# A change to a kernel

A Trainium2 kernel in Tile. Each change is traced through the code before it is run; then its result is given, and at the end why.

## The kernel

This version passes the check below. Parts that the changes do not touch are left out, as marked.

~~~python
import math
from contextlib import ExitStack
import concourse.bass as bass
import concourse.tile as tile
from concourse import mybir
from concourse.masks import make_identity
from concourse._compat import with_exitstack
F32 = mybir.dt.float32
I32 = mybir.dt.int32
AF = mybir.ActivationFunctionType
ALU = mybir.AluOpType
AX = mybir.AxisListType
PSUM = bass.MemoryType.PSUM
# ... lines 14 to 17 left out
P = 128
G = 4
T = G * P
H = 8
class Weights:
    def __init__(self, tc, const, a):
        self.tc, self.nc, self.const, self.a = tc, tc.nc, const, a
        self.queue = tc.nc.scalar
    def tile(self, shape, name, dtype=F32):
        return self.const.tile(shape, dtype, tag=name, name=name)
    def w(self, name, t=None):
        w = self.a[name]
        if t is None:
            t = self.tile([P, w.shape[0] // P, w.shape[1]], "w_" + name)
        self.nc.sync.dma_start(t, w.rearrange("(c p) n -> p c n", p=P))
        return t
    def col(self, name):
        v = self.a[name]
        t = self.tile([P, v.shape[0] // P], "c_" + name)
        with self.nc.allow_non_contiguous_dma(reason="a bias vector as columns"):
            self.queue.dma_start(t, v.rearrange("(c p) -> p c", p=P))
        return t
    def row(self, name, first=None, t=None):
        v = self.a[name]
        n = 1
        for s in v.shape:
            n *= s
        n = first or n
        if t is None:
            t = self.tile([P, n], "r_" + name)
        self.queue.dma_start(
            t, bass.AP(tensor=v.tensor, offset=v.offset, ap=[[0, P], [1, n]])
        )
        return t
    def row_sum(self, n1, n2, t=None):
        r1, r2 = self.row(n1), self.row(n2, t=t)
        self.nc.gpsimd.tensor_add(r1, r1, r2)
        return r1
    def constants(self):
        nc = self.nc
        self.ident = self.tile([P, P], "ident")
        make_identity(nc, self.ident)
        self.ones = self.tile([P, P // 4], "ones")
        nc.vector.memset(self.ones, 1.0)
        self.eps = self.tile([P, 1], "eps")
        nc.vector.memset(self.eps, EPS)
        self.lo = self.tile([P, 1], "lo")
        nc.vector.memset(self.lo, LO)
        self.none = self.tile([1, 1], "none")
        self.mhalf = self.tile([P, G], "mhalf")
        nc.vector.memset(self.mhalf, -0.5)
    def columns(self, wt, arow, scr, name):
        nch, d = wt.shape[1], wt.shape[2]
        wa = self.tile([P, nch, 2], "wa_" + name)
        for c in range(nch):
            for s in range(2):
                self.nc.vector.scalar_tensor_tensor(
                    scr, wt[:, c, :], 1.0, arow[:, s * d : (s + 1) * d],
# ... lines 76 to 78 left out
def over(r, n=G):
    return r[:, None, :].to_broadcast([P, n, r.shape[1]])
def flat(t):
    return t.rearrange("p b d -> p (b d)")
def fast_pass(ctx, tc, a, out):
    nc = tc.nc
    x, xT, adjT = a["x"], a["xT"], a["adjT"]
    TOK, D = x.shape
    NG = TOK // T
    NCH = D // P
    DH = D // H
    HC = P // DH
    FF = a["L0_gnn_W1"].shape[1]
    NF = FF // P
    SCALE = 1.0 / math.sqrt(DH)
    const = ctx.enter_context(tc.tile_pool(name="const", bufs=1))
    io = ctx.enter_context(tc.tile_pool(name="io", bufs=4))
    w2p = ctx.enter_context(tc.tile_pool(name="work", bufs=2))
    w3p = ctx.enter_context(tc.tile_pool(name="work3", bufs=3))
    w1p = ctx.enter_context(tc.tile_pool(name="work1", bufs=1))
# ... lines 99 to 105 stand in the diff
        xt = (w2p if g == 1 else w1p).tile(
            [P, NCH, T], F32, tag="yT" if g == 1 else "xT", name=f"xT_{g}"
        )
        nc.sync.dma_start(
            xt, xT[:, g * T : (g + 1) * T].rearrange("(c p) t -> p c t", p=P)
        )
        return xt
    def load_rest(g):
        ad = w3p.tile([P, G, P], I32, tag="adj", name=f"adj_{g}")
        nc.sync.dma_start(ad, adjT[:, g * G : (g + 1) * G, :])
        xr = io.tile([P, G, D], F32, tag="x", name=f"x_{g}")
        nc.sync.dma_start(
            xr, x[g * T : (g + 1) * T, :].rearrange("(b p) d -> p b d", p=P)
        )
        return ad, xr
    def entered(g):
# ... lines 122 to 143 stand in the diff
        n = math.prod(shape)
# ... lines 145 to 165 stand in the diff
    g1r = k.row("L0_gnn_g1")
    be1b2 = k.row_sum("L0_gnn_beta1", "L0_gnn_b2", cut(D))
    second = entered(1)
    w2 = forms("L0_gnn_W2")
    NU = D + 4
    gw = flat(w1p.tile([P, G, NU], F32, tag="wh", name="gw"))[:, : 2 * NCH * D].rearrange(
        "p (i c n) -> p i c n", i=2, c=NCH
    )
    ga = flat(w1p.tile([P, G, D + 2], F32, tag="yh", name="ga"))[:, : 4 * D].rearrange(
        "p (i n) -> p i n", i=2
    )
    for i in range(2):
        k.w(f"L1_gnn_W{i + 1}", gw[:, i])
        k.row(f"L1_gnn_a{i + 1}", t=ga[:, i])
    g2c, be2c = k.col("L0_gnn_g2"), k.col("L0_gnn_beta2")
    g2r, be2r = k.row("L0_gnn_g2"), k.row("L0_gnn_beta2")
    u1, c1 = forms("L1_gnn_w_ff1"), k.col("L1_gnn_b_ff1")
    u2 = forms("L1_gnn_w_ff2")
    h1c, he1c = k.col("L1_gnn_g_ln1"), k.col("L1_gnn_b_ln1")
    h1r = k.row("L1_gnn_g_ln1")
    he1c2 = k.row_sum("L1_gnn_b_ln1", "L1_gnn_b_ff2", cut(D))
    h2r, he2r = k.row("L1_gnn_g_ln2"), k.row("L1_gnn_b_ln2")
    def mm_tile(name):
        return ps_s.tile([P, T], F32, tag="s", name=name)
    wu = k.tile([P, NCH, NU], "wu")
    def graph_weights():
        scr = small2.tile([P, 2, P], F32, tag="x22", name="gscr")
        wa1 = k.columns(gw[:, 0], ga[:, 0], flat(scr), "1")
# ... lines 194 to 200 stand in the diff
            pt = mm_tile(f"pgt_{m}")
            for c in range(NCH):
                nc.tensor.transpose(
                    pt[:, c * P : (c + 1) * P], gw[:, 0, c, m * P : (m + 1) * P], k.ident
                )
            nc.scalar.copy(gw1T[:, m, :], pt[:, :D])
        yield
        for m in range(NCH):
            pu = mm_tile(f"pgw_{m}")
            for cols, rhs in ((slice(0, D), gw[:, 1]), (slice(D, D + 2), wa2)):
                for c in range(NCH):
                    nc.tensor.matmul(
                        pu[:, cols], gw1T[:, c, m * P : (m + 1) * P], rhs[:, c, :],
                        start=(c == 0), stop=(c == NCH - 1),
                    )
            nc.scalar.copy(wu[:, m, : D + 2], pu[:, : D + 2])
        nc.vector.tensor_copy(wu[:, :, D + 2 :], wa1)
        yield
    c_adj = k.tile([P, NG], "c_adj")
    c_att = k.tile([P, 2, NG, 2], "c_att")
    c_gat = k.tile([P, NG, 2, G], "c_gat")
    c_out = k.tile([P, NG, G, 2], "c_out")
    seeded = ps_1.tile([P, T], F32, tag="fb", name="seeded")
    def transposed(y, gc, bc, n):
        yT = w2p.tile([P, NCH, T], F32, tag="yT", name="yT_" + n)
        for c in range(NCH):
            pt = ps_s.tile([P, T], F32, tag="s", name=f"pt_{n}_{c}")
# ... lines 228 to 231 left out
            nc.scalar.activation(
                yT[:, c, :], pt, AF.Identity, bias=bc[:, c : c + 1], scale=gc[:, c : c + 1]
# ... lines 234 to 237 left out
    def variances(S, i, bs):
        if ("mv", i) not in S:
            S["mv", i] = (
                c_out[:, S["g"]] if i == 3
                else small.tile([P, G, 2], F32, tag="mv", name=f"mv_{i}_{S['g']}")
            )
        st = small.tile([P, 2, 6], F32, tag="st", name=f"st_{i}_{S['g']}_{bs.start}")
        for b in range(bs.start, bs.stop):
            nc.vector.bn_stats(st[:, b % 2, :], S["x"][:, b, :])
        for b in range(bs.start, bs.stop):
            nc.vector.bn_aggr(S["mv", i][:, b, :], st[:, b % 2, :])
    def added(S, i, p, po):
        x = flat(S["x"][:, pair(p), :])
        nc.vector.tensor_add(x, po, x)
        variances(S, i, pair(p))
    def root(S, i, bs=slice(0, G)):
        n = f"{i}_{S['g']}_{bs.start}"
# ... lines 255 to 257 left out
    def normed(S, i, bs=slice(0, G)):
        x, mv, rs = S["x"], S["mv", i], S["rs", i]
        scalar = i < 3 or bs.stop - bs.start < G
        if scalar:
            sh = small.tile([P, G], F32, tag="sh", name=f"sh_{i}_{S['g']}_{bs.start}")
# ... lines 263 to 265 left out
        for b in range(bs.start, bs.stop):
            if scalar:
                nc.scalar.activation(
                    x[:, b, :], x[:, b, :], AF.Identity, bias=sh[:, b : b + 1],
# ... lines 270 to 278 left out
    def scaled(S, i, step, ps=range(G // 2)):
        for p in ps:
            x = S["x"][:, pair(p)]
            op = (nc.vector.tensor_mul, nc.vector.tensor_add)[step]
            op(x, x, over(rows[i][step], 2))
    def norm(S, i):
        root(S, i)
        yield
        normed(S, i)
        yield
        for step in range(2):
            scaled(S, i, step)
            yield
    TH = T // 2
    def turned(S, i):
        n = f"{i}_{S['g']}"
        S["xT", i + 1] = yT = transposed(S["x"], *cols[i], n)
        if i == 1:
            return
        S["yS", i + 1] = ys = w1p.tile([P, 4, TH], F32, tag="yS", name="yS_" + n)
        a11, a21, a12, a22 = (yT[:, c, h * TH : (h + 1) * TH] for c in range(2) for h in range(2))
        nc.vector.tensor_sub(ys[:, 2], a11, a21)
        nc.vector.tensor_add(ys[:, 0], a21, a22)
        nc.vector.tensor_sub(ys[:, 1], a22, ys[:, 2])
        nc.vector.tensor_sub(ys[:, 3], a12, ys[:, 1])
    def ffn(S, i, wa, ba, func, wb_):
        n = f"{i}_{S['g']}"
        yT, ys, x = S["xT", i], S["yS", i], S["x"]
        a11, _, a12, a22 = (yT[:, c, h * TH : (h + 1) * TH] for c in range(2) for h in range(2))
        s1, s2, s3, s4 = (ys[:, m] for m in range(4))
# ... lines 309 to 312 left out
        def product(bank, form, m, r, start=False):
            for s in range(2):
                f = 2 * r + s
                nc.tensor.matmul(
                    bank[:, s * TH : (s + 1) * TH], wa[:, form, 0, f * P : (f + 1) * P], m,
                    start=start and s == 0, stop=True, skip_group_check=True,
                )
        def product2(bank, form, m, start=False):
            for s in range(2):
                for f in range(NF // 2):
                    nc.tensor.matmul(
                        bank[:, s * P : (s + 1) * P], m[:, f, s * P : (s + 1) * P],
                        wb_[:, form, f, :], start=start and s + f == 0, stop=True,
                        skip_group_check=True,
                    )
        def hidden(k2, h, r=None):
            f0, f1 = (0, NF // 2) if r is None else (2 * r, 2 * r + 2)
            return hT[:, k2 * NF // 2 + f0 : k2 * NF // 2 + f1, h * TH : (h + 1) * TH]
        def activated(src, r, k2, h):
            o = hidden(k2, h, r)
            for s in range(2):
                f = k2 * NF // 2 + 2 * r + s
                nc.scalar.activation(
                    o[:, s], o[:, s] if src is None else src[:, s * TH : (s + 1) * TH], func,
                    bias=ba[:, f : f + 1],
# ... lines 338 to 340 left out
        def begun(r):
            pa = ps_1.tile([P, T], F32, tag="fa", name=f"ph1_{n}_{r}")
            product(pa, B11, a11, r, True)
            return pa
        pa = begun(0)
        nc.scalar.copy(seeded, pa)
        yield
        for r in range(RN):
            rs = slice(2 * r, 2 * r + 2)
            pe = ps_1.tile([P, T], F32, tag="fe", name=f"ph7_{n}_{r}")
            product(pe, T3, s3, r, True)
            p7 = w1p.tile([P, T], F32, tag="p7", name=f"p7_{n}_{r}")
            nc.scalar.copy(p7, pe)
            yield
            product(seeded, T2, s2, r)
            p16 = w1p.tile([P, T], F32, tag="p16", name=f"p16_{n}_{r}")
            nc.scalar.copy(p16, seeded)
            yield
            product(pa, B21, a12, r)
            activated(pa, r, 0, 0)
            yield
            product(seeded, T1, s1, r)
            nc.vector.tensor_add(hidden(1, 1, r), halves(seeded), halves(p7))
            activated(None, r, 1, 1)
            yield
            product(pe, T4, a22, r)
            nc.vector.tensor_add(hidden(0, 1, r), halves(pe), halves(p16))
# ... lines 368 to 372 left out
            product(seeded, B22, s4, r)
# ... lines 374 to 377 left out
            if r + 1 < RN:
                nc.scalar.copy(seeded, pa)
            yield
        def quarter(q, k2):
            return x[:, pair(q), k2 * P : (k2 + 1) * P]
        def bank(t):
            return t[:, : 2 * P].rearrange("p (b d) -> p b d", b=2)
        def part(name):
            return small2.tile([P, 2, P], F32, tag=name, name=f"{name}_{n}")
        pa = ps_1.tile([P, T], F32, tag="fa", name=f"po1_{n}")
        product2(pa, B11, hidden(0, 0), True)
        nc.scalar.copy(seeded[:, : 2 * P], pa[:, : 2 * P])
        yield
        pe = ps_1.tile([P, T], F32, tag="fe", name=f"po7_{n}")
        product2(pe, T3, h3, True)
        x22 = part("x22")
        nc.vector.tensor_add(x22, bank(pe), quarter(1, 1))
        yield
        product2(seeded, T2, h2)
        x21 = part("x21")
        nc.vector.tensor_add(x21, bank(seeded), quarter(1, 0))
        yield
        product2(pa, B21, hidden(1, 0))
        nc.vector.tensor_add(quarter(0, 0), bank(pa), quarter(0, 0))
        yield
        product2(seeded, T1, hidden(0, 1))
        nc.vector.tensor_add(quarter(1, 1), bank(seeded), x22)
# ... lines 405 to 408 left out
        product2(pe, T4, hidden(1, 1))
        nc.vector.tensor_add(quarter(1, 0), bank(pe), x21)
        variances(S, i, pair(1))
        yield
        product2(seeded, B22, hidden(1, 0))
        nc.vector.tensor_add(quarter(0, 1), bank(seeded), quarter(0, 1))
# ... lines 415 to 417 left out
    def first_ffn(S):
        yield from ffn(S, 1, w1, b1, AF.Gelu, w2)
    def second_ffn(S):
        yield from ffn(S, 3, u1, c1, AF.Relu, u2)
    def table(func):
        nc.scalar.activation(k.none, k.eps[:1], func)
    gelu, exp = lambda: table(AF.Gelu), lambda: table(AF.Exp)
    def in_order(*steps):
        for s in steps:
            if callable(s):
                s()
                continue
            gen, n = s if isinstance(s, tuple) else (s, 1)
            for _ in range(n):
                next(gen, None)
    def prepared(S):
# ... lines 434 to 471 stand in the diff
                for s in range(HC):
                    rs = slice(s * DH, (s + 1) * DH)
                    nc.tensor.matmul(
                        pss[s][:, u, c, :], kT[rs, c, bs], qT[rs, c, bs],
                        start=True, stop=True,
                    )
# ... lines 478 to 483 stand in the diff
        )
        for s in range(HC):
            nc.vector.tensor_mul(
                pm[:, s], S["e", p][:, s],
                S["ad"][:, pair(p), None, :].to_broadcast([P, 2, NCH, P]),
            )
    def sums(S, p):
        e, pm = S["e", p], S["pm", p]
# ... lines 492 to 503 stand in the diff
                        d0 = r * D + c * P + s * DH
                        nc.tensor.matmul(
                            pav[s * DH : (s + 1) * DH, u, c, :],
# ... lines 507 to 512 stand in the diff
            rd, pden, AF.Identity, accum_out=c_att[:, 1, g, p : p + 1]
        )
        nc.scalar.activation(
            pden, pden, AF.Relu, bias=k.lo, scale=-1.0, accum_out=c_att[:, 0, g, p : p + 1]
        )
        yield
        nc.vector.reciprocal(rd[:, 0], rd[:, 0])
        yield
        nc.vector.reciprocal(rd[:, 1], rd[:, 1])
        for u in range(2):
            bs = slice((2 * p + u) * P, (2 * p + u + 1) * P)
            nc.vector.tensor_mul(oT[:, :, bs], pav[:, u], rd[:, u])
        yield
# ... lines 526 to 538 stand in the diff
                for c in range(NCH):
                    nc.tensor.matmul(
                        po[:, s * D : (s + 1) * D], oT[:, c, b * P : (b + 1) * P], wo[:, c, :],
# ... lines 542 to 547 stand in the diff
        if direct:
            for b in range(G):
                nc.tensor.matmul(
                    pr[:, b * P : (b + 1) * P], columns[:, b : b + 1].to_broadcast([P, P]), k.ident,
                    start=True, stop=True,
                )
            return pr.rearrange("p (b i) -> p b i", b=G)
# ... lines 555 to 574 stand in the diff
        for b in range(G):
            nc.vector.scalar_tensor_tensor(
                s[:, b, :], s[:, b, :], 1.0, S["ad"][:, b, :],
                op0=ALU.mult, op1=ALU.mult, accum_out=den[:, b : b + 1],
            )
        rd = small.tile([P, G], F32, tag="gr", name="gr_" + n)
        nc.vector.tensor_scalar(rd, den, LO, None, op0=ALU.max)
        nc.vector.reciprocal(rd, rd)
        nc.vector.tensor_mul(s, s, rd[:, :, None].to_broadcast([P, G, P]))
        yield
    def layer1(S):
        n, yT = str(S["g"]), S["xT", 2]
        wh = w1p.tile([P, G, NU], F32, tag="wh", name="wh_" + n)
        for b in range(G):
            pw = ps_s.tile([P, T], F32, tag="s", name=f"pw_{n}_{b}")
            for c in range(NCH):
                nc.tensor.matmul(
                    pw[:, :NU], yT[:, c, b * P : (b + 1) * P], wu[:, c, :],
                    start=(c == 0), stop=(c == NCH - 1),
                )
            nc.scalar.copy(wh[:, b, :], pw[:, :NU])
            if b % 2:
                yield
        target = spread(wh[:, :, D + 3], n + "_0", S["direct"] == 0)
        yield
        yield from edges(target, wh[:, :, D + 2 : D + 3], S, 0)
        yh = w1p.tile([P, G, D + 2], F32, tag="yh", name="yh_" + n)
        for b in range(G):
            py = ps_s.tile([P, T], F32, tag="s", name=f"py_{n}_{b}")
            nc.tensor.matmul(
# ... lines 605 to 611 stand in the diff
        for p in range(G // 2):
            po = ps_s.tile([P, T], F32, tag="s", name=f"pg2_{n}_{p}")
            for s in range(2):
                b = 2 * p + s
                nc.tensor.matmul(
                    po[:, s * D : (s + 1) * D], S["att"][:, b, :], yh[:, b, :D],
                    start=True, stop=True,
                )
            added(S, 2, p, po)
        yield
    def store(S, bs=slice(0, G)):
        t0 = S["g"] * T
        nc.sync.dma_start(
            out[t0 + bs.start * P : t0 + bs.stop * P, :].rearrange("(b p) d -> p b d", p=P),
            S["x"][:, bs],
        )
    ok = k.tile([P, 5], "ok")
    ext = k.tile([P, 5], "ext")
    def checks():
        gat = c_gat.rearrange("p g l b -> p (g l b)")
        for i, (t, op) in enumerate(
# ... lines 633 to 635 left out
            )
        ):
            nc.vector.tensor_reduce(ext[:, i : i + 1], t, AX.X, op)
        nc.vector.tensor_scalar(ok[:, 0:1], ext[:, 0:1], LO, None, op0=ALU.is_ge)
        nc.vector.tensor_scalar(ok[:, 1:3], ext[:, 1:3], HI, None, op0=ALU.is_le)
        nc.vector.tensor_scalar(ok[:, 3:5], ext[:, 3:5], 0.0, None, op0=ALU.is_le)
    ET = mybir.EngineType
    with tc.manual_schedule(engines={ET.PE, ET.Activation, ET.DVE, ET.SP, ET.Pool}):
        for _ in range(4):
            nc.tensor.matmul(seeded, k.ident, over(k.ident), start=True, stop=True)
        none = iter(())
        st = [first, second] + [None] * (NG - 2)
        S1 = st[1]
# ... lines 649 to 663 stand in the diff
        for g in range(NG - 1):
            S, S1 = st[g], st[g + 1]
# ... lines 666 to 705 stand in the diff
        f2 = second_ffn(S1)
        in_order(f2, n3, (f2, 3), n2, n3, (f2, 4), n2, n3, (f2, 4), n3, lambda: store(S), (f2, 2))
        checks()
        in_order((f2, 6))
        root(S1, 3, pair(1))
        in_order(f2)
        normed(S1, 3, pair(1))
        in_order(f2)
        root(S1, 3, pair(0))
        for p in (1, 0):
            if p == 0:
                normed(S1, 3, pair(0))
# ... lines 718 to 724 stand in the diff
    nc.vector.tensor_reduce(good[:, 0:1], same, AX.X, ALU.min)
    nc.vector.tensor_reduce(good[:, 1:2], ok, AX.X, ALU.min)
    nc.vector.tensor_mul(good[:, 2:3], good[:, 0:1], good[:, 1:2])
    pf = mm_tile("pflag")
    nc.tensor.matmul(pf[:1, :1], good[:, 2:3], k.ones[:, 0:1], start=True, stop=True)
    bad = k.tile([1, 1], "bad", I32)
    nc.vector.tensor_scalar(bad, pf[:1, :1], float(P), None, op0=ALU.is_lt)
    flag = nc.values_load(bad[0:1, 0:1], min_val=0, max_val=1)
    return flag
def general_pass(ctx, tc, a, out):
    nc = tc.nc
    x, xT, adjT = a["x"], a["xT"], a["adjT"]
    TOK, D = x.shape
    NG = TOK // T
    NCH = D // P
    DH = D // H
    HC = P // DH
    R = a["L0_gnn_Wv"].shape[0]
    FF = a["L0_gnn_W1"].shape[1]
    NF = FF // P
    SCALE = 1.0 / math.sqrt(DH)
    const = ctx.enter_context(tc.tile_pool(name="g_const", bufs=1))
    io = ctx.enter_context(tc.tile_pool(name="g_io", bufs=1))
    wp = ctx.enter_context(tc.tile_pool(name="g_work", bufs=1))
    small = ctx.enter_context(tc.tile_pool(name="g_small", bufs=4))
    ps_s = ctx.enter_context(tc.tile_pool(name="g_ps_s", bufs=2, space=PSUM))
    ps_av = ctx.enter_context(tc.tile_pool(name="g_ps_av", bufs=1, space=PSUM))
    ps_mm = ctx.enter_context(tc.tile_pool(name="g_ps_mm", bufs=3, space=PSUM))
    k = Weights(tc, const, a)
    k.constants()
    neg = k.tile([P, 1], "neg")
    nc.vector.memset(neg, NEG)
    wq, wk, bq, bk = k.w("L0_gnn_Wq"), k.w("L0_gnn_Wk"), k.col("L0_gnn_bq"), k.col("L0_gnn_bk")
    wv = k.tile([P, NCH, R, D], "wv")
    for c in range(NCH):
        nc.sync.dma_start(
            wv[:, c], a["L0_gnn_Wv"][:, c * P : (c + 1) * P, :].rearrange("r p n -> p r n")
        )
    bv = k.row("L0_gnn_bv")
    wo, bo = k.w("L0_gnn_Wo"), k.row("L0_gnn_bo")
    w1, b1, w2 = k.w("L0_gnn_W1"), k.col("L0_gnn_b1"), k.w("L0_gnn_W2")
    g1c, be1c, g2c, be2c = (
        k.col("L0_gnn_" + v) for v in ("g1", "beta1", "g2", "beta2")
    )
    g1r, g2r, be2r = k.row("L0_gnn_g1"), k.row("L0_gnn_g2"), k.row("L0_gnn_beta2")
    be1b2 = k.row_sum("L0_gnn_beta1", "L0_gnn_b2")
    u1, c1, u2 = k.w("L1_gnn_w_ff1"), k.col("L1_gnn_b_ff1"), k.w("L1_gnn_w_ff2")
    h1c, he1c, h1r = k.col("L1_gnn_g_ln1"), k.col("L1_gnn_b_ln1"), k.row("L1_gnn_g_ln1")
    he1c2 = k.row_sum("L1_gnn_b_ln1", "L1_gnn_b_ff2")
    h2r, he2r = k.row("L1_gnn_g_ln2"), k.row("L1_gnn_b_ln2")
    scr = k.tile([P, D], "scr")
    def gat_weights(s):
        w = k.w("L1_gnn_W" + s)
        wa = k.columns(w, k.row("L1_gnn_a" + s), scr, s)
# ... lines 779 to 781 left out
        for c in range(NCH):
            nc.vector.tensor_copy(wb[:, c, :], wa[:, c, 1:2].to_broadcast([P, P]))
        return wt, wb
    gats = gat_weights("1"), gat_weights("2")
    def mm_tile(name):
        return ps_mm.tile([P, T], F32, tag="mm", name=name)
    def normed(t, n):
        st = small.tile([P, G, 6], F32, tag="st", name="gst_" + n)
        mv = small.tile([P, G, 2], F32, tag="mv", name="gmv_" + n)
        for b in range(G):
            nc.vector.bn_stats(st[:, b, :], t[:, b, :])
            nc.vector.bn_aggr(mv[:, b, :], st[:, b, :])
        sd = small.tile([P, G], F32, tag="sd", name="gsd_" + n)
        nc.scalar.activation(sd, mv[:, :, 1], AF.Sqrt, bias=k.eps)
# ... lines 796 to 804 left out
    def scaled(y, gr, br, n):
        o = wp.tile([P, G, D], F32, tag="res", name="gres_" + n)
        nc.gpsimd.tensor_mul(o, y, over(gr))
        nc.gpsimd.tensor_add(o, o, over(br))
        return o
    def transposed(y, gc, bc, n):
        yT = wp.tile([P, NCH, T], F32, tag="yT", name="gyT_" + n)
        for c in range(NCH):
            pt = mm_tile(f"gpt_{n}_{c}")
# ... lines 814 to 817 left out
            nc.scalar.activation(
                yT[:, c, :], pt, AF.Identity, bias=bc[:, c : c + 1], scale=gc[:, c : c + 1]
            )
        return yT
    def projected(pairs, res, n):
        t = wp.tile([P, G, D], F32, tag="t", name="gt_" + n)
        for p in range(G // 2):
            po = mm_tile(f"gpo_{n}_{p}")
            for s in range(2):
                ops = pairs(2 * p + s)
                for f, (lhs, rhs) in enumerate(ops):
                    nc.tensor.matmul(
                        po[:, s * D : (s + 1) * D], lhs, rhs,
                        start=(f == 0), stop=(f == len(ops) - 1),
                    )
            nc.vector.tensor_add(
                flat(t[:, 2 * p : 2 * p + 2, :]), po, flat(res[:, 2 * p : 2 * p + 2, :])
            )
        return t
# ... lines 837 to 849 left out
    def attention(oT, qT, kT, v, ad, b):
# ... lines 851 to 853 left out
        for u in range(HC // 2):
            pss = ps_s.tile([P, 2, 4, P], F32, tag="s", name=f"gps_{n}_{u}")
# ... lines 856 to 876 left out
            pm = wp.tile([P, R, 4, P], F32, tag="pm", name=f"gpm_{n}_{u}")
# ... lines 878 to 898 left out
        rd = wp.tile([P, 2, P], F32, tag="rd", name="grd_" + n)
        nc.vector.reciprocal(rd, pav[:, 2:4, :])
        nc.vector.tensor_mul(oT[:, :, bs], pav[:, 0:2, :], rd)
    def gat(hT, weights, mask, n):
        wt, wb = weights
        wh = wp.tile([P, G, D + 1], F32, tag="wh", name="gwh_" + n)
# ... lines 905 to 912 left out
        pb = mm_tile("gpb_" + n)
        for c in range(NCH):
            nc.tensor.matmul(pb, wb[:, c, :], hT[:, c, :], start=(c == 0), stop=(c == NCH - 1))
        s = wp.tile([P, G, P], F32, tag="gs", name="ggs_" + n)
# ... lines 917 to 930 left out
        rd = small.tile([P, G], F32, tag="gr", name="ggr_" + n)
        nc.vector.reciprocal(rd, den)
        att = wp.tile([P, G, P], F32, tag="att", name="gatt_" + n)
        nc.gpsimd.tensor_mul(att, s, rd[:, :, None].to_broadcast([P, G, P]))
        return wh, att
    with tc.For_i(0, NG, 1) as g:
        t0 = g * T
        xt = io.tile([P, NCH, T], F32, tag="xT", name="gxT")
        nc.sync.dma_start(xt, xT[:, bass.ds(t0, T)].rearrange("(c p) t -> p c t", p=P))
        ad = io.tile([P, G, P], I32, tag="adj", name="gadj")
# ... lines 941 to 944 left out
        qT = wp.tile([P, NCH, T], F32, tag="qT", name="gqT")
        kT = wp.tile([P, NCH, T], F32, tag="kT", name="gkT")
        for o, w, bias in ((qT, wq, bq), (kT, wk, bk)):
            for m in range(NCH):
                pq = mm_tile(f"gpq_{m}")
# ... lines 950 to 956 left out
        nc.vector.tensor_scalar(mask, ad, 0.0, None, op0=ALU.is_le)
        oT = wp.tile([P, NCH, T], F32, tag="oT", name="goT")
        for b in range(G):
            v = wp.tile([P, R * D], F32, tag="v", name=f"gv_{b}")
            rr = T // D
            for m in range(R // rr):
                pv = mm_tile(f"gpv_{b}_{m}")
# ... lines 964 to 981 left out
        wh, att = gat(yT, gats[0], mask, "0")
# ... lines 983 to 991 left out
        wh, att = gat(hT1, gats[1], mask, "1")
# ... lines 993 to 1004 left out
def kernel(**inputs):
# ... lines 1006 to 1013 left out
    B, N, D = x.shape
# ... lines 1015 to 1030 left out
~~~

## The check

Each version is built for the chip and then run in the instruction-level simulator with its race detector on. The run must end, and the outputs must be finite and agree with the reference within bounds. A version can fail by a data race, a semaphore race, a deadlock, NaN or inf, wrong values, a read of memory that it has not written, or a refusal by the build. The simulator fills memory that was never written with NaN and refuses most reads of bytes that still belong to an earlier tile. Tile gives a tile its slot at its first write; tiles of one tag take their slots in the order in which the code first writes them, while other ready work may be reordered; a deadlock over slots is found when the kernel is built.

## Change 1, to the kernel above

~~~diff
--- before.py
+++ after.py
@@ -99,7 +99,7 @@
     small = ctx.enter_context(tc.tile_pool(name="small", bufs=4))
     small2 = ctx.enter_context(tc.tile_pool(name="small2", bufs=1))
     dram = ctx.enter_context(tc.tile_pool(name="dram", bufs=2, space=bass.MemoryType.DRAM))
-    ps_s = ctx.enter_context(tc.tile_pool(name="ps_s", bufs=4, space=PSUM))
+    ps_s = ctx.enter_context(tc.tile_pool(name="ps_s", bufs=2, space=PSUM))
     ps_1 = ctx.enter_context(tc.tile_pool(name="ps_1", bufs=1, space=PSUM))
     k = Weights(tc, const, a)
     def load_xT(g):
@@ -122,22 +122,21 @@
         xt = load_xT(g)
         ad, xr = load_rest(g)
         return dict(xt=xt, ad=ad, x=xr, g=g, direct={NG - 1: 0, NG - 2: 1}.get(g, 2))
-    k.constants()
-    first = dict(g=0, direct=0, xt=load_xT(0))
-    wq, wk = k.w("L0_gnn_Wq"), k.w("L0_gnn_Wk")
-    bq, bk = k.col("L0_gnn_bq"), k.col("L0_gnn_bk")
-    wv = k.tile([P, NCH, 2, D], "wv")
-    for c in range(NCH):
-        nc.sync.dma_start(
-            wv[:, c], a["L0_gnn_Wv"][0:2, c * P : (c + 1) * P, :].rearrange("r p n -> p r n")
-        )
-    bv = k.row("L0_gnn_bv", 2 * D)
-    first["ad"], first["x"] = load_rest(0)
-    for c in range(NCH):
-        nc.vector.tensor_sub(wv[:, c, 1], wv[:, c, 1], wv[:, c, 0])
-    nc.vector.tensor_sub(bv[:, D:], bv[:, D:], bv[:, :D])
-    bo = k.row("L0_gnn_bo")
-    k.queue = nc.sync
+    B11, B21, B22, T4, T1, T2, T3 = range(7)
+    def halved(name, half):
+        kh, nh = half(0).shape[0] // 2, half(0).shape[1]
+        w = k.tile([P, 7, kh // P, nh], "w_" + name)
+        for i, j, h in ((B11, 0, 0), (B21, 1, 0), (T1, 0, 1), (B22, 1, 1)):
+            nc.sync.dma_start(
+                w[:, i], half(h)[j * kh : (j + 1) * kh, :].rearrange("(c p) n -> p c n", p=P)
+            )
+        return w
+    def forms(name):
+        nh = a[name].shape[1] // 2
+        return halved(name, lambda h: a[name][:, h * nh : (h + 1) * nh])
+    def combined(w):
+        for o, p, q in ((T3, B22, T1), (T1, T1, B11), (T2, B22, T1), (T4, B21, T2)):
+            nc.gpsimd.tensor_sub(w[:, o], w[:, p], w[:, q])
     temp = flat(w1p.tile([P, NF, T], F32, tag="hT", name="temp"))
     taken = [0]
     def cut(*shape):
@@ -145,21 +144,21 @@
         taken[0] += n
         t = temp[:, taken[0] - n : taken[0]]
         return t.rearrange("p (c n) -> p c n", c=shape[0]) if len(shape) > 1 else t
-    B11, B21, B22, T4, T1, T2, T3 = range(7)
-    def forms(name):
-        kh, nh = a[name].shape[0] // 2, a[name].shape[1] // 2
-        w = k.tile([P, 7, kh // P, nh], "w_" + name)
-        for i, j, h in ((B11, 0, 0), (B21, 1, 0), (B22, 1, 1), (T1, 0, 1)):
-            nc.sync.dma_start(
-                w[:, i],
-                a[name][j * kh : (j + 1) * kh, h * nh : (h + 1) * nh].rearrange(
-                    "(c p) n -> p c n", p=P
-                ),
-            )
-        return w
-    def combined(w):
-        for o, p, q in ((T3, B22, T1), (T1, T1, B11), (T2, B22, T1), (T4, B21, T2)):
-            nc.gpsimd.tensor_sub(w[:, o], w[:, p], w[:, q])
+    k.constants()
+    first = dict(g=0, direct=0, xt=load_xT(0))
+    wqk = halved("qk", lambda h: a["L0_gnn_W" + "qk"[h]])
+    bq, bk = k.col("L0_gnn_bq"), k.col("L0_gnn_bk")
+    wv = halved("v", lambda h: a["L0_gnn_Wv"][h])
+    bvs, bv = k.row("L0_gnn_bv", 2 * D, cut(2 * D)), k.tile([P, D], "bv")
+    b0 = k.tile([P, NCH], "b0")
+    with nc.allow_non_contiguous_dma(reason="a bias vector as columns"):
+        nc.scalar.dma_start(b0, a["L0_gnn_bv"][0].rearrange("(c p) -> p c", p=P))
+    first["ad"], first["x"] = load_rest(0)
+    for w, b in ((T1, B11), (B22, B21)):
+        nc.vector.tensor_sub(wv[:, w], wv[:, w], wv[:, b])
+    nc.vector.tensor_sub(bv, bvs[:, D:], bvs[:, :D])
+    bo = k.row("L0_gnn_bo")
+    k.queue = nc.sync
     wo = k.w("L0_gnn_Wo")
     g1c, be1c = k.col("L0_gnn_g1"), k.col("L0_gnn_beta1")
     w1, b1 = forms("L0_gnn_W1"), k.col("L0_gnn_b1")
@@ -194,7 +193,7 @@
         yield
         wa2 = k.columns(gw[:, 1], ga[:, 1], flat(scr), "2")
         yield
-        gw1T = flat(w2p.tile([P, G, P], F32, tag="spread", name="gw1T")).rearrange(
+        gw1T = flat(w1p.tile([P, G, P], F32, tag="spread", name="gw1T")).rearrange(
             "p (c n) -> p c n", c=NCH
         )
         for m in range(NCH):
@@ -434,38 +433,127 @@
         g, xr, ad = S["g"], S["x"], S["ad"]
         for p in range(G // 2):
             nc.vector.tensor_add(xr[:, pair(p)], xr[:, pair(p)], over(bo, 2))
-        scr = w2p.tile([P, G, P], F32, tag="gs", name=f"scr_{g}")
+        scr = w1p.tile([P, G, P], F32, tag="gs", name=f"scr_{g}")
         nc.vector.scalar_tensor_tensor(
             flat(scr), flat(ad), 1.0, flat(ad),
             op0=ALU.subtract, op1=ALU.mult, accum_out=c_adj[:, g : g + 1],
         )
     def projections(S):
         n, xt = str(S["g"]), S["xt"]
-        for o, w, bias in (("qT", wq, bq), ("kT", wk, bk)):
+        for h, (o, bias) in enumerate((("qT", bq), ("kT", bk))):
             S[o] = w1p.tile([P, NCH, T], F32, tag=o, name=f"{o}_{n}")
             for m in range(NCH):
                 pq = mm_tile(f"pq_{n}_{m}")
                 for c in range(NCH):
                     nc.tensor.matmul(
-                        pq, w[:, c, m * P : (m + 1) * P], xt[:, c, :],
+                        pq, wqk[:, PLAIN[c][h], 0, m * P : (m + 1) * P], xt[:, c, :],
                         start=(c == 0), stop=(c == NCH - 1),
                     )
                 nc.scalar.activation(S[o][:, m, :], pq, AF.Identity, bias=bias[:, m : m + 1])
                 yield
+        S["v"] = v = w1p.tile([P, G, 2 * D], F32, tag="v", name="v_" + n)
         for b in range(G):
-            S["v", b] = v = w1p.tile([P, 2 * D], F32, tag=f"v{b}", name=f"v_{n}_{b}")
             pv = mm_tile(f"pv_{n}_{b}")
-            for c in range(NCH):
-                nc.tensor.matmul(
-                    pv, xt[:, c, b * P : (b + 1) * P], wv[:, c].rearrange("p r d -> p (r d)"),
-                    start=(c == 0), stop=(c == NCH - 1),
-                )
-            nc.vector.tensor_add(v, pv, bv)
+            for h in range(2):
+                for c in range(NCH):
+                    nc.tensor.matmul(
+                        pv[:, h * D : (h + 1) * D], xt[:, c, b * P : (b + 1) * P],
+                        wv[:, PLAIN[c][h], 0, :], start=(c == 0), stop=(c == NCH - 1),
+                    )
+            nc.scalar.copy(v[:, b, :D], pv[:, :D])
+            nc.vector.tensor_add(v[:, b, D:], pv[:, D:], bv)
+            yield
+    PLAIN = ((B11, T1), (B21, B22))
+    def projected(S):
+        n, xt = str(S["g"]), S["xt"]
+        a11, a21, a12, a22 = (xt[:, c, h * TH : (h + 1) * TH] for c in range(2) for h in range(2))
+        xs = w1p.tile([P, NCH, T], F32, tag="oT", name="xS_" + n)
+        s1, s2, s3, s4 = (xs[:, c, h * TH : (h + 1) * TH] for c in range(2) for h in range(2))
+        nc.vector.tensor_sub(s3, a11, a21)
+        nc.vector.tensor_add(s1, a21, a22)
+        nc.vector.tensor_sub(s2, a22, s3)
+        nc.vector.tensor_sub(s4, a12, s2)
+        yield
+        qk = [
+            w1p.tile([P, NCH, T], F32, tag=o, name=f"{o}_{n}") for o in ("qT", "kT")
+        ]
+        S["qT"], S["kT"] = qk
+        S["v"] = v = w1p.tile([P, G, 2 * D], F32, tag="v", name="v_" + n)
+        for values in range(2):
+            if values:
+                tmp = flat(w1p.tile([P, G, NU], F32, tag="wh", name="pv17_" + n))
+            else:
+                tmp = w1p.tile([P, HC, 2, NCH, P], F32, tag="pm", name="pq17_" + n)
+                tmp = tmp.rearrange("p s u c i -> p (s u c i)")
+            p1, p7 = (
+                tmp[:, i * T : (i + 1) * T].rearrange("p (s t) -> p s t", s=2) for i in range(2)
+            )
+            p16 = w1p.tile([P, 2, NCH, P], F32, tag="rd", name=f"p{'qv'[values]}16_{n}")
+            p16 = p16.rearrange("p u c i -> p u (c i)")
+            x, y = (
+                ps_1.tile([P, T], F32, tag=t, name=f"p{'qv'[values]}{t}_{n}") for t in ("qa", "qb")
+            )
+            x2, y2 = (t.rearrange("p (s t) -> p s t", s=2) for t in (x, y))
+            def product(bank, form, m, start=False):
+                for s in range(2):
+                    if values:
+                        ops = m[:, s * P : (s + 1) * P], wv[:, form, 0, :]
+                    else:
+                        ops = wqk[:, form, 0, s * P : (s + 1) * P], m
+                    nc.tensor.matmul(
+                        bank[:, s * TH : (s + 1) * TH], *ops, start=start and s == 0, stop=True,
+                        skip_group_check=True,
+                    )
+            def result(k2, h):
+                if values:
+                    return v[:, 2 * h : 2 * h + 2, k2 * D : (k2 + 1) * D]
+                return qk[k2][:, :, h * TH : (h + 1) * TH]
+            def biased(o, t, k2):
+                if values and k2:
+                    nc.vector.tensor_add(o, t, over(bv, 2))
+                elif values:
+                    nc.scalar.copy(o, t)
+                else:
+                    for c in range(2):
+                        nc.scalar.activation(
+                            o[:, c], t[:, c], AF.Identity, bias=(bq, bk)[k2][:, c : c + 1]
+                        )
+            product(x, B11, a11, True)
+            yield
+            biased(p1, x2, 0)
+            yield
+            product(y, B21, a12, True)
+            yield
+            nc.vector.tensor_add(result(0, 0), y2, p1)
+            yield
+            product(x, T2, s2)
+            yield
+            biased(p16, x2, 0)
+            yield
+            product(y, T3, s3, True)
+            yield
+            biased(p7, y2, 1)
+            yield
+            product(x, T1, s1)
+            yield
+            nc.vector.tensor_add(result(1, 1), x2, p7)
+            yield
+            product(y, T4, a22)
+            yield
+            nc.vector.tensor_add(result(0, 1), y2, p16)
+            yield
+            product(x, B22, s4)
+            yield
+            biased(result(1, 0), x2, 1)
             yield
     def scores(S, p):
         qT, kT = S["qT"], S["kT"]
         n = f"{S['g']}_{p}"
-        pss = [ps_s.tile([P, 2, NCH, P], F32, tag="s", name=f"ps_{n}_{s}") for s in range(HC)]
+        banks = ((ps_1, "qa"), (ps_1, "qb"), (ps_s, "s"), (ps_s, "s"))
+        pss = [
+            pool.tile([P, 2, NCH, P], F32, tag=t, name=f"ps_{n}_{s}")
+            for s, (pool, t) in enumerate(banks if p == 0 else banks[2:] + banks[:2])
+        ]
         for u in range(2):
             bs = slice((2 * p + u) * P, (2 * p + u + 1) * P)
             for c in range(NCH):
@@ -478,6 +566,8 @@
         S["e", p] = e = w1p.tile([P, HC, 2, NCH, P], F32, tag="e", name="e_" + n)
         for s in range(HC):
             nc.scalar.activation(e[:, s], pss[s], AF.Exp, scale=SCALE)
+            if s == 1:
+                yield
     def masked(S, p):
         S["pm", p] = pm = w1p.tile(
             [P, HC, 2, NCH, P], F32, tag="pm", name=f"pm_{S['g']}_{p}"
@@ -492,12 +582,8 @@
         n = f"{S['g']}_{p}"
         pden = ps_s.tile([P, 2, NCH, P], F32, tag="s", name="pden_" + n)
         pav = ps_1.tile([P, 2, NCH, P], F32, tag="av", name="pav_" + n)
-        for s in range(HC):
-            nc.tensor.matmul(
-                pden[s * DH : (s + 1) * DH], k.ones, e[:, s], start=True, stop=True
-            )
         for u in range(2):
-            v = S["v", 2 * p + u]
+            v = S["v"][:, 2 * p + u]
             for c in range(NCH):
                 for r, m in enumerate((e, pm)):
                     for s in range(HC):
@@ -507,6 +593,10 @@
                             v[:, d0 : d0 + DH], m[:, s, u, c, :],
                             start=(r == 0), stop=(r == 1),
                         )
+        for s in range(HC):
+            nc.tensor.matmul(
+                pden[s * DH : (s + 1) * DH], k.ones, e[:, s], start=True, stop=True
+            )
         g, oT = S["g"], S["oT"]
         rd = w1p.tile([P, 2, NCH, P], F32, tag="rd", name="rd_" + n)
         nc.scalar.activation(
@@ -526,13 +616,7 @@
     def attention(S):
         n = str(S["g"])
         S["oT"] = oT = w1p.tile([P, NCH, T], F32, tag="oT", name="oT_" + n)
-        for p in range(G // 2):
-            scores(S, p)
-            yield
-            masked(S, p)
-            yield
-            yield from sums(S, p)
-        for p in range(G // 2):
+        def output(p):
             po = mm_tile(f"pwo_{n}_{p}")
             for s in range(2):
                 b = 2 * p + s
@@ -542,6 +626,18 @@
                         start=(c == 0), stop=(c == NCH - 1),
                     )
             added(S, 0, p, po)
+        for p in range(G // 2):
+            parts = scores(S, p)
+            next(parts)
+            if p == 0:
+                yield
+            next(parts, None)
+            yield
+            masked(S, p)
+            yield
+            yield from sums(S, p)
+        for p in range(G // 2):
+            output(p)
             yield
     def spread(columns, n, direct):
         pr = ps_s.tile([P, T], F32, tag="s", name="pr_" + n)
@@ -555,20 +651,21 @@
         nc.tensor.transpose(pr[:G, :P], columns, k.ident)
         line = small2.tile([G, P], F32, tag="line", name="line_" + n)
         nc.vector.tensor_copy(line, pr[:G, :P])
-        t = w2p.tile([P, G, P], F32, tag="spread", name="spread_" + n)
+        t = w1p.tile([P, G, P], F32, tag="spread", name="spread_" + n)
         hbm = dram.tile([G, P], F32, tag="hbm", name="hbm_" + n)
         nc.sync.dma_start(hbm, line)
         nc.sync.dma_start(t, hbm.partition_broadcast(P))
         return t
     def edges(target, source, S, l):
         n = f"{S['g']}_{l}"
-        S["att"] = s = w2p.tile([P, G, P], F32, tag="gs", name="gs_" + n)
+        S["att"] = s = w1p.tile([P, G, P], F32, tag="gs", name="gs_" + n)
         for b in range(G):
             nc.scalar.activation(
                 s[:, b, :], target[:, b, :], AF.Identity, bias=source[:, b, :]
             )
         yield
         nc.vector.scalar_tensor_tensor(s, s, ALPHA, s, op0=ALU.mult, op1=ALU.max)
+        yield
         nc.scalar.activation(s, s, AF.Exp)
         yield
         den = c_gat[:, S["g"], l, :]
@@ -605,7 +702,8 @@
                 py[:, : D + 2], S["att"][:, b, :], wh[:, b, : D + 2], start=True, stop=True
             )
             nc.scalar.copy(yh[:, b, :], py[:, : D + 2])
-        yield
+            if b % 2:
+                yield
         target = spread(yh[:, :, D + 1], n + "_1", S["direct"] < 2)
         yield
         yield from edges(target, yh[:, :, D : D + 1], S, 1)
@@ -649,15 +747,23 @@
         gwu, pr, at = graph_weights(), projections(first), attention(first)
         pr1, at1 = projections(S1), attention(S1)
         n0, n1_, n0_ = norm(first, 0), norm(first, 1), norm(S1, 0)
-        prepared(first)
+        def output_bias():
+            pb = mm_tile("pb0")
+            for c in range(NCH):
+                nc.tensor.matmul(
+                    pb[:, :D], b0[:, c : c + 1].to_broadcast([P, P]), wo[:, c, :],
+                    start=(c == 0), stop=(c == NCH - 1),
+                )
+            nc.vector.tensor_add(bo, bo, pb[:, :D])
+            prepared(first)
         in_order(
-            lambda: combined(w1), (pr, 4), at, (pr, 2), at, (pr, 2), at, lambda: combined(w2), (at, 3), (pr1, 2),
-            (at, 2), (pr1, 2), (at, 3), pr1, at, at1, n0, n0, pr1, at1, lambda: turned(first, 0), (at1, 2),
+            lambda: combined(w1), (pr, 4), (at, 2), (pr, 2), at, (pr, 2), at, output_bias, lambda: combined(w2), (at, 3), (pr1, 2),
+            (at, 2), (pr1, 2), (at, 3), pr1, at, (at1, 2), n0, n0, pr1, at1, lambda: turned(first, 0), (at1, 2),
         )
         f1 = first_ffn(first)
         prepared(S1)
         in_order(
-            gelu, lambda: combined(u1), (f1, 4), pr1, f1, f1, at1, at1, f1, pr1, f1, n0, at1, (f1, 2), n0, f1, at1,
+            gelu, (f1, 4), pr1, f1, f1, at1, at1, f1, pr1, lambda: combined(wqk), lambda: combined(wv), lambda: combined(u1), f1, n0, at1, (f1, 2), n0, f1, at1,
             (f1, 3), gwu, at1, f1, gwu, f1, at1, gwu,
             f1, at1, f1, gwu, at1, lambda: combined(u2), f1, n0_, f1, n0_, (f1, 3), lambda: turned(S1, 0), n1_, (n0_, 2),
         )
@@ -666,40 +772,49 @@
             more = g + 2 < NG
             f1, f2 = first_ffn(S1), second_ffn(S)
             n1, n2 = norm(S1, 1), norm(S, 2)
-            pr = at = n0 = none
+            at = n0 = none
+            if g == 0:
+                st[2] = entered(2)
+                pr = projected(st[2])
             if more:
-                S2 = st[g + 2] = entered(g + 2)
-                pr, at, n0 = projections(S2), attention(S2), norm(S2, 0)
-            ready = (lambda: prepared(S2)) if more else (lambda: None)
+                S2 = st[g + 2]
+                at, n0 = attention(S2), norm(S2, 0)
             ahead = lambda: turned(S, 2)
+            ready = (lambda: prepared(st[g + 2])) if more else (lambda: None)
             if g == 0:
                 in_order((f1, 2), n1_, pr, (f1, 2), lambda: turned(S, 1), f1, (n1_, 2), f1)
                 l1 = layer1(S)
                 in_order(
-                    l1, l1, l1, f1, l1, f1, pr, l1, (f1, 2), l1, pr, (f1, 2), l1, f1, pr, l1, (f1, 2), exp, l1, l1, pr, f1, l1, f1,
-                    f1, l1, n2, f1, at, n2, at, f1, pr, pr, lambda: turned(S, 2), (at, 3), f1, f1, pr, n1, pr
+                    l1, l1, l1, f1, (pr, 2), l1, f1, (pr, 2), (l1, 2), f1, (pr, 2), f1, l1, (pr, 2), f1, (pr, 2), f1, l1, l1, f1, l1,
+                    (pr, 2), f1, l1, (pr, 2), exp, (at, 2), f1, (l1, 2),
                 )
             else:
                 n3 = norm(st[g - 1], 3)
                 in_order(
-                    pr, lambda: turned(S1, 0), pr, *(() if more else (f2_,)), f1, f2_, n3, f1, n0_, (f1, 4), n0_, (f1, 2), n3, l1, f1, f1, l1, n3,
-                    (f1, 3), pr, n3, lambda: store(st[g - 1]), f1, f1, exp, l1, l1, pr, f1, l1, f1,
-                    f1, l1, n2, f1, at, n2, at, f1, pr, pr, *((ahead,) if more else ()), (at, 3), f1,
-                    f1, pr, n1, *(() if more else (ahead,)),
-                )
+                    pr, lambda: turned(S1, 0), (pr, 2), *(() if more else (f2_,)), f1, l1, gelu, (pr, 2), f2_, n3, f1, l1, pr,
+                    n0_, f1, (pr, 2), (f1, 3), n0_, l1, f1, (pr, 2), l1, f1, n3, (pr, 2), f1, l1, f1, n3, (pr, 2),
+                    (f1, 3), n3, lambda: store(st[g - 1]), f1, (n1_, 2), exp, (at, 2), f1, (l1, 3),
+                )
+            in_order(
+                f1, (pr, 2), l1, f1, (pr, 2), at, f1, (pr, 2), l1, n2, (pr, 2), f1, n2, (pr, 2), f1, (pr, 2), f1, (pr, 2), ahead, at, f1, n1,
+            )
             if not more:
                 break
             l1 = layer1(S1)
+            pr = none
+            if g + 3 < NG:
+                st[g + 3] = entered(g + 3)
+                pr = projected(st[g + 3])
             in_order(
-                (f2, 2), n1, pr, (n2, 2), f2, at, (f2, 2), lambda: turned(S1, 1), (f2, 2), at, (n1, 2),
-                (f2, 2), l1, at, ready, (f2, 4), l1, f2, at, f2, l1, (f2, 2), at, at, f2, at, n0, l1, f2,
-                n0, l1, gelu, f2, l1, *((f2,) if g + 3 < NG else ()),
-            )
-            n0_, f2_ = n0, f2
+                f2, at, (f2, 2), n1, at, f2, at, (f2, 2), lambda: turned(S1, 1), f2, at, (n2, 2), (f2, 2),
+                at, f2, l1, ready, (f2, 3), l1, f2, at, f2, l1, (f2, 2), at, at, f2, at, n0, l1, f2,
+                n0, l1, pr, f2, *((f2,) if g + 3 < NG else ()),
+            )
+            n0_, n1_, f2_ = n0, n1, f2
         in_order(f2, n1, (f2, 2), lambda: turned(S1, 1))
         l1 = layer1(S1)
         in_order(
-            (f2, 2), (l1, 3), f2, l1, (f2, 2), l1, n1, (f2, 2), l1, n1, (f2, 2), l1, f2, l1, n2, f2, l1, l1, n2, (f2, 3), l1, (f2, 2), l1,
+            (f2, 2), (l1, 3), f2, l1, (f2, 2), (l1, 2), n1, (f2, 2), (l1, 2), n1, (f2, 2), l1, f2, l1, n2, f2, (l1, 2), l1, n2, (f2, 3), l1, (f2, 2), l1,
         )
         n2, n3 = norm(S1, 2), norm(S, 3)
         in_order(n2, f2, n2, (f2, 3), lambda: turned(S1, 2))
@@ -718,7 +833,7 @@
             for step in range(2):
                 scaled(S1, 3, step, (p,))
             store(S1, pair(p))
-    same = flat(w2p.tile([P, G, P], F32, tag="gs", name="same"))[:, : NG * G * 2]
+    same = flat(w1p.tile([P, G, P], F32, tag="gs", name="same"))[:, : NG * G * 2]
     fin = c_out.rearrange("p g b s -> p (g b s)")
     nc.vector.tensor_tensor(same, fin, fin, op=ALU.is_equal)
     good = k.tile([P, 3], "good")
~~~

### Trace

1. Hunks in order.
   - `ps_s` drops from 4 to 2 banks.
   - `forms`/`combined` move up, and `halved` is new. `wqk` and `wv` become 7-form tiles, `bvs` is cut from `temp`, and `b0` is new.
   - `gw1T`, `gs` and `spread` move to the one-slot pool `w1p`.
   - `projections` reads `PLAIN` forms and writes one `v` tile. `projected` is new and uses banks `qa`/`qb` and tags `oT`, `pm`, `wh`, `rd`.
   - `scores` takes banks `qa`, `qb`, `s`, `s` and yields midway. `sums` issues `pav` before `pden`. `attention` gains `output`.
   - `edges` and `layer1` gain yields. `output_bias` is new.
   - All `in_order` lists are rewritten, and `same` moves to `w1p`.

2. PSUM count. `ps_s` has 2 banks; `ps_1` has tags fa, fb, fe, av, qa, qb, which is 6. The total is 8 banks, and each tile is 512 fp32, so it fills one bank exactly.

3. SBUF. `wqk` is 7×1×256×4 = 7168 B against 4096 for wq and wk. `wv` is 7168 against 4096. `bv` is 1024 against 2048. `gs` and `spread` each lose a 2048 B slot. The net is about +1 KiB per partition. The total cannot be formed from the printed lines; growth is small.

4. Are the plain forms right? `halved` loads B11=(j0,h0), B21=(j1,h0), T1=(j0,h1), B22=(j1,h1). `PLAIN[c][h]` gives row chunk c of matrix h, which matches. `combined(wqk)` overwrites T1, so both plain generators must finish first. `projections` has 4+4 yields. `pr` runs 4+2+2 = 8. `pr1` runs 2+2+1+1 = 6, then 2 more before `combined(wqk), combined(wv)`. Every plain read is issued before, and Tile orders the write after the reads. Slots T2, T3, T4 are written by `combined` before `projected` first reads them.

5. Algebra of `projected`. The unpack gives a11, a21, a12, a22. s3=a11-a21, s1=a21+a22, s2=a21+a22-a11, s4=a12-s2. Bank x goes p1, then p1+p6, then +p5, then +s4·B22. Bank y is a12·B21, then a new start with s3·T3, then a22·(B21-T2). The results C11, C22, C21, C12 agree with the Winograd form. Biases: p1 and p16 carry k2=0; p7 and the last one carry k2=1; each result receives exactly one. For values, half 0 has no bias and half 1 adds `bv`.

6. Is the dropped value-0 bias restored? Weights e divided by the sum of e add to one, so b0 passes straight through to b0·wo. `output_bias` computes this with `b0[:, c : c + 1].to_broadcast([P, P])` as stationary and adds it to `bo` before `prepared(first)`. Attention output is steps 12 and 13 of `at`; `output_bias` comes after step 4. `prepared(S1)` also follows.

7. Accumulation bits. `start=start and s == 0` clears the whole bank's bits. The s=1 matmul then finds clear bits and overwrites, as the Trainium skill states for `first_mm` on a bank. Later products find set bits and add. The second start on y comes after `result(0, 0)` is read.

8. Attention step numbers: 1–2 scores p0, 3 masked, 4–6 sums, 7 scores p1, 8 masked, 9–11 sums, 12–13 output. For `first` the calls are 2+1+1+3+2+3+1 = 13. `pr` has run 8 steps before step 4, so all of v exists. S1's qT is first written after step 7, and its v at `pr1` step 5, after step 12. S1's sums p0 (at1 step 4) needs blocks 0 and 1, written at `pr1` 5 and 6; sums p1 follows `pr1` 8.

9. The mid-scores yield leaves two `s` banks unread. Could another `s` tile be demanded there? That would block PE before the releasing Exp. Steps 1 and 2 always come as `(at1, 2)` or `(at, 2)`, and for `first` as `(at, 2)`; nothing lies between. For p=1 both `next` calls run without an outer yield.

10. Who shares `qa`/`qb`? `projected` yields 1+14+14 = 29. For g=0: 1, then seven pairs, giving 15 before `exp, (at, 2)`. The query/key half is thus just finished, and the value half has not written its new x. The common list has seven pairs, reaching 29 before `at` step 4. For g>0: 1 carried over, then 1+2+2+1+2+2+2+2 = 14, again 15. Both tags are therefore released before scores p0 takes them, and the value half waits only on Exps already issued.

11. A direct `spread` holds one `s` bank across a yield, while scores needs two. `layer1` yields 15 times; the target is held at 3→4 and 10→11. At g=0 (direct) l1 reaches 11 before `(at, 2)`. At g>0 l1 stands at 10 during `(at, 2)`, so a PSUM target would deadlock. Direct values below 2 occur there only for g=NG-2, where `at = none`. In between, direct is 2 and the target goes through DRAM. The last group has no scores left.

12. One-slot tags.
   - `wh`: last read at l1 9; the value half writes after l1 13. The next `wh` is written after pr 29.
   - `gs`: att ends at l1 15 in the common list; `ready` comes after l1 1 of the next group, before its att at l1 4.
   - `oT`: xs is last read at pr 28, and oT is written at `at` 6. The next xs write follows `at` 13 (4 + 9 calls).
   - `pm`: the q/k temporaries in it are last read at pr 11; masked is `at` 3.
   - `rd`: pv16 ends before `at` 4.

   Each order holds.

13. Input buffers. `entered(g + 3)` runs when layer 1 of group g is over, so adj is live for g+1..g+3, three slots. x is live for g..g+3, four slots, group g-1 having been stored. xT is free since pr 26.

14. Generator totals. f1 takes 6+9+7 = 22 at g=0 (22 before the change), and 15+7 at g>0. f2 takes 20 plus 1 or 0, finished by one or two `f2_`. l1 sums to 5+5+3+2 = 15, and the last list gives 15. n3 has 4 steps before its store. The `(n1_, 2)` scaling precedes l1 15. The two `n0_` follow `turned(S1, 0)`, by f1 step 6. The lines that fix where ffn's residual adds begin are partly left out.

15. Operand rules. Vector adds have one PSUM input each. In the new projection code Scalar reads PSUM and writes SBUF. `combined` on GpSimd touches SBUF only. `cut(2 * D)` lies in `temp`, which is defined above it. `a["L0_gnn_bv"][0]` assumes a two-dimensional bias; the shape is not printed.

16. Nothing found reaches a failure. The riskiest access is scores p0 taking `qa`/`qb` between the two halves of `projected`; the 15-step count before `exp, (at, 2)` closes it. The remaining doubt is SBUF room and the lines left out. The forecast is a pass.

Verdict before the run: it passes the check (chance of passing: 83 in 100).

### Result

The version passed the check.

## Why change 1 passed

A near version read memory that it had not written, or went out of bounds:

~~~text
RuntimeError: Attempt to read data for sbuf tensor v_2_1031 (id: 123) accessed memory that's potentially conflicting with
  - v_1_456 (line 454, 
~~~

From that version to this one:

~~~diff
--- before.py
+++ after.py
@@ -797,5 +797,5 @@
                 )
             in_order(
-                f1, (pr, 2), l1, f1, at, (pr, 2), f1, (pr, 2), l1, n2, f1, (pr, 2), n2, (pr, 2), f1, f1, (pr, 2), ahead, at, f1, n1,
+                f1, (pr, 2), l1, f1, (pr, 2), at, f1, (pr, 2), l1, n2, (pr, 2), f1, n2, (pr, 2), f1, (pr, 2), f1, (pr, 2), ahead, at, f1, n1,
             )
             if not more:
@@ -807,5 +807,5 @@
                 pr = projected(st[g + 3])
             in_order(
-                f2, at, (f2, 2), n1, at, f2, at, f2, lambda: turned(S1, 1), (f2, 2), at, (n2, 2), (f2, 2),
+                f2, at, (f2, 2), n1, at, f2, at, (f2, 2), lambda: turned(S1, 1), f2, at, (n2, 2), (f2, 2),
                 at, f2, l1, ready, (f2, 3), l1, f2, at, f2, l1, (f2, 2), at, at, f2, at, n0, l1, f2,
                 n0, l1, pr, f2, *((f2,) if g + 3 < NG else ()),
~~~

The fragile place is the one-slot tile `v` that `projected` fills by quarters. The generator makes 29 steps: one for the sums, then 14 for q/k and 14 for values. Its last step runs `biased(result(1, 0), x2, 1)`, which writes `v[:, 0:2, D:]`. Step 4 of `attention` begins `sums(S, 0)`, whose `pav` matmuls read both halves of blocks 0 and 1. So all 29 steps must be traced before the `at` that follows `ahead`.

At `exp, (at, 2)` the count is 15 on both paths: 1 plus seven pairs at g=0, and 1 carried plus 14 later. The common list holds seven `(pr, 2)`, and 15 + 14 = 29.

The near version's list holds six, ending at 27. Steps 28 and 29 are missing when `sums` reads, and `pr = none` then drops the generator, so they never run. The second-half columns of blocks 0 and 1 in `v_2` still hold `v_1`, the earlier tile of that slot. The message names exactly that pair, on a read of `v_2`.

The deciding rule is in the message and the stated check: the simulator refuses most reads of bytes that still belong to an earlier tile, this matmul's read of `v_2` among them. Ordering existing accesses cannot supply a write that was never issued. A chip run of the near version is not run; the code would have it use group 1's values there.

The trace in hindsight. The forecast was right. Step 10 decided it: "The common list has seven pairs, reaching 29 before `at` step 4" is the very count the near version gets wrong (27). The trace used it for the release of `qa` and `qb`, though. It checked `v` only for the first two groups, in step 8, and step 12 omits `v` from its one-slot tags, so the riskiest access was misplaced.

One sentence of step 1 is false: not all `in_order` lists are rewritten. The diff keeps `in_order((f1, 2), n1_, pr, (f1, 2), lambda: turned(S, 1), f1, (n1_, 2), f1)` and `in_order(f2, n1, (f2, 2), lambda: turned(S1, 1))`, among others, as unchanged context. The later counts use the lists as printed, so nothing rests on that sentence.

Steps 3, 14 and 15 left the SBUF total, the residual lines of `ffn` and the shape of `L0_gnn_bv` open; the pass settles these for the check.

To carry over. When a producer generator is advanced by hand-written step lists, total its steps up to each read by the consumer and compare with the yield that follows its last write of what that read touches. In a one-slot tag, a missing final step leaves part of the previous tile in place.
